# Cross-attention chunk loop re-pipelined: value product delayed by a second chunk, finishing stage split in two, denominator accumulation moved earlier

A Trainium2 kernel in raw Bass, reviewed for correctness before it was run.

## The reference

~~~python
import numpy as np
import jax
import jax.numpy as jnp
def _softmax(x, axis=-1):
    return jax.nn.softmax(x, axis=axis)
def _gelu(x):
    return jax.nn.gelu(x, approximate=True)
def _silu(x):
    return jax.nn.silu(x)
def _sigmoid(x):
    return jax.nn.sigmoid(x)
def _layernorm(x, axis=-1, eps=1e-05):
    m = jnp.mean(x, axis=axis, keepdims=True)
    v = jnp.var(x, axis=axis, keepdims=True)
    return (x - m) / jnp.sqrt(v + eps)
def _scatter_add(tgt, idx, src, axis=0):
    return tgt.at[idx].add(src)
def _segment_sum(src, seg, n):
    return jax.ops.segment_sum(src, seg, n)
kernel_name = 'mk_perceiver_d1_seqx_r2_e246e9'
def setup_inputs(seed: int=0):
    np.random.seed(seed)
    _w = jnp.asarray
    def _rec_inputs():
        import jax
        import jax.numpy as jnp
        _rk = jax.random.key(seed)
        x = 7.22e-05 + 1 * jax.random.normal(jax.random.fold_in(_rk, 1), (8, 64, 512), jnp.float32)
        _lenS = 64 - jax.random.randint(jax.random.fold_in(_rk, 7), (8,), 0, max(1, 64 // 4) + 1, jnp.int32)
        _lenS2 = 1601 - jax.random.randint(jax.random.fold_in(_rk, 8), (8,), 0, max(1, 1601 // 4) + 1, jnp.int32)
        _ctx_1024P = jax.random.normal(jax.random.fold_in(_rk, 11), (8, 16, 512), jnp.float32)
        _ctx_1024c = jax.random.dirichlet(jax.random.fold_in(_rk, 511), 0.3 * jnp.ones((16,), jnp.float32), (8, 1601))
        _ctx_1024t = jnp.einsum('bsk,bkd->bsd', _ctx_1024c, _ctx_1024P)
        _ctx_1024t = _ctx_1024t * jax.lax.rsqrt(jnp.mean(jnp.square(_ctx_1024t)) + 1e-12) * 0.953939
        ctx_1024 = 4.13588e-05 + 0.999923 * (_ctx_1024t + 0.3 * jax.random.normal(jax.random.fold_in(_rk, 611), (8, 1601, 512), jnp.float32))
        return (x, ctx_1024)
    x, ctx_1024 = _rec_inputs()
    def _L0_xattn_setup():
        import jax, jax.numpy as jnp
        import numpy as np
        B, SQ, SKV, E, H = (4, 1024, 1024, 512, 16)
        HD = E // H
        def stablemax(x):
            s = jnp.where(x >= 0, x + 1.0, 1.0 / (1.0 - x))
            return s / jnp.sum(s, axis=-1, keepdims=True)
        key = jax.random.key(seed)
        ks = jax.random.split(key, 6)
        scale = 1.0 / np.sqrt(E)
        return {'query': jax.random.normal(ks[0], (B, SQ, E), jnp.float32), 'key_value': jax.random.normal(ks[1], (B, SKV, E), jnp.float32), 'Wq': jax.random.normal(ks[2], (E, E), jnp.float32) * scale, 'bq': jnp.zeros((E,), jnp.float32), 'Wk': jax.random.normal(ks[3], (E, E), jnp.float32) * scale, 'bk': jnp.zeros((E,), jnp.float32), 'Wv': jax.random.normal(ks[4], (E, E), jnp.float32) * scale, 'bv': jnp.zeros((E,), jnp.float32), 'Wo': jax.random.normal(ks[5], (E, E), jnp.float32) * scale, 'bo': jnp.zeros((E,), jnp.float32)}
    _L0_xattn_all = _L0_xattn_setup()
    _L0_xattn_in = {k: v for k, v in _L0_xattn_all.items() if k in ('Wq', 'bq', 'Wk', 'bk', 'Wv', 'bv', 'Wo', 'bo')}
    del _L0_xattn_all
    def _L0_attn_setup():
        import jax, jax.numpy as jnp
        import numpy as np
        B, T, C = (4, 1024, 512)
        NQ, D = (8, C // 8)
        key = jax.random.key(seed)
        ks = jax.random.split(key, 6)
        s = 0.02
        return {'x': jax.random.normal(ks[0], (B, T, C), dtype=jnp.float32), 'Wk': jax.random.normal(ks[1], (C, D), dtype=jnp.float32) * s, 'Wv': jax.random.normal(ks[2], (C, D), dtype=jnp.float32) * s, 'Wq': jax.random.normal(ks[3], (NQ, C, D), dtype=jnp.float32) * s, 'Wp': jax.random.normal(ks[4], (NQ * D, C), dtype=jnp.float32) * s, 'bp': jnp.zeros((C,), dtype=jnp.float32)}
    _L0_attn_all = _L0_attn_setup()
    _L0_attn_in = {k: v for k, v in _L0_attn_all.items() if k in ('Wk', 'Wv', 'Wq', 'Wp', 'bp')}
    del _L0_attn_all
    def _L0_ffn_setup():
        import jax, jax.numpy as jnp
        import numpy as np
        D_MODEL = 512
        HIDDEN = 2048
        NUM_EXPERTS = 8
        TOP_K = 2
        NUM_SHARED = 2
        def _gelu(x):
            return jax.nn.gelu(x, approximate=False)
        key = jax.random.key(seed)
        ks = jax.random.split(key, 12)
        s = 0.02
        return {'x': jax.random.normal(ks[0], (2, 1024, D_MODEL), dtype=jnp.float32), 'rW': jax.random.normal(ks[1], (D_MODEL, NUM_EXPERTS), dtype=jnp.float32) * s, 'rb': jnp.zeros((NUM_EXPERTS,), dtype=jnp.float32), 'W1': jax.random.normal(ks[2], (NUM_EXPERTS, D_MODEL, HIDDEN), dtype=jnp.float32) * s, 'b1': jnp.zeros((NUM_EXPERTS, HIDDEN), dtype=jnp.float32), 'W2': jax.random.normal(ks[3], (NUM_EXPERTS, HIDDEN, D_MODEL), dtype=jnp.float32) * s, 'b2': jnp.zeros((NUM_EXPERTS, D_MODEL), dtype=jnp.float32), 'sW1': jax.random.normal(ks[4], (NUM_SHARED, D_MODEL, HIDDEN), dtype=jnp.float32) * s, 'sb1': jnp.zeros((NUM_SHARED, HIDDEN), dtype=jnp.float32), 'sW2': jax.random.normal(ks[5], (NUM_SHARED, HIDDEN, D_MODEL), dtype=jnp.float32) * s, 'sb2': jnp.zeros((NUM_SHARED, D_MODEL), dtype=jnp.float32)}
    _L0_ffn_all = _L0_ffn_setup()
    _L0_ffn_in = {k: v for k, v in _L0_ffn_all.items() if k in ('rW', 'rb', 'W1', 'b1', 'W2', 'b2', 'sW1', 'sb1', 'sW2', 'sb2')}
    del _L0_ffn_all
    return {'x': x, 'ctx_1024': ctx_1024, 'L0_xattn_Wq': _L0_xattn_in['Wq'], 'L0_xattn_bq': _L0_xattn_in['bq'], 'L0_xattn_Wk': _L0_xattn_in['Wk'], 'L0_xattn_bk': _L0_xattn_in['bk'], 'L0_xattn_Wv': _L0_xattn_in['Wv'], 'L0_xattn_bv': _L0_xattn_in['bv'], 'L0_xattn_Wo': _L0_xattn_in['Wo'], 'L0_xattn_bo': _L0_xattn_in['bo'], 'L0_attn_Wk': _L0_attn_in['Wk'], 'L0_attn_Wv': _L0_attn_in['Wv'], 'L0_attn_Wq': _L0_attn_in['Wq'], 'L0_attn_Wp': _L0_attn_in['Wp'], 'L0_attn_bp': _L0_attn_in['bp'], 'L0_ffn_rW': _L0_ffn_in['rW'], 'L0_ffn_rb': _L0_ffn_in['rb'], 'L0_ffn_W1': _L0_ffn_in['W1'], 'L0_ffn_b1': _L0_ffn_in['b1'], 'L0_ffn_W2': _L0_ffn_in['W2'], 'L0_ffn_b2': _L0_ffn_in['b2'], 'L0_ffn_sW1': _L0_ffn_in['sW1'], 'L0_ffn_sb1': _L0_ffn_in['sb1'], 'L0_ffn_sW2': _L0_ffn_in['sW2'], 'L0_ffn_sb2': _L0_ffn_in['sb2']}
def reference(x, ctx_1024, L0_xattn_Wq, L0_xattn_bq, L0_xattn_Wk, L0_xattn_bk, L0_xattn_Wv, L0_xattn_bv, L0_xattn_Wo, L0_xattn_bo, L0_attn_Wk, L0_attn_Wv, L0_attn_Wq, L0_attn_Wp, L0_attn_bp, L0_ffn_rW, L0_ffn_rb, L0_ffn_W1, L0_ffn_b1, L0_ffn_W2, L0_ffn_b2, L0_ffn_sW1, L0_ffn_sb1, L0_ffn_sW2, L0_ffn_sb2):
    import jax
    import jax.numpy as jnp
    def _L0_xattn_ref(query, key_value, Wq, bq, Wk, bk, Wv, bv, Wo, bo):
        import jax, jax.numpy as jnp
        import numpy as np
        B, SQ, SKV, E, H = (4, 1024, 1024, 512, 16)
        HD = E // H
        def stablemax(x):
            s = jnp.where(x >= 0, x + 1.0, 1.0 / (1.0 - x))
            return s / jnp.sum(s, axis=-1, keepdims=True)
        b = query.shape[0]
        q = query @ Wq.T + bq
        k = key_value @ Wk.T + bk
        v = key_value @ Wv.T + bv
        q = q.reshape(b, -1, H, HD).transpose(0, 2, 1, 3)
        k = k.reshape(b, -1, H, HD).transpose(0, 2, 1, 3)
        v = v.reshape(b, -1, H, HD).transpose(0, 2, 1, 3)
        scores = jnp.einsum('bhqd,bhkd->bhqk', q, k) / np.sqrt(HD).astype(np.float32)
        attn = stablemax(scores)
        context = jnp.einsum('bhqk,bhkd->bhqd', attn, v)
        context = context.transpose(0, 2, 1, 3).reshape(b, -1, E)
        return context @ Wo.T + bo
    def _L0_attn_ref(x, Wk, Wv, Wq, Wp, bp):
        import jax, jax.numpy as jnp
        import numpy as np
        B, T, C = (4, 1024, 512)
        NQ, D = (8, C // 8)
        b, t, c = x.shape
        scale = c ** (-0.5)
        k = x @ Wk
        v = x @ Wv
        q = jnp.einsum('btc,qcd->bqtd', x, Wq)
        wei = jnp.einsum('bqtd,bsd->bqts', q, k) * scale
        causal = jnp.tril(jnp.ones((t, t), dtype=bool))
        wei = jnp.where(causal, wei, -jnp.inf)
        wei = jax.nn.softmax(wei, axis=-1)
        out = jnp.einsum('bqts,bsd->btqd', wei, v)
        out = out.reshape(b, t, -1)
        return out @ Wp + bp
    def _L0_ffn_ref(x, rW, rb, W1, b1, W2, b2, sW1, sb1, sW2, sb2):
        import jax, jax.numpy as jnp
        import numpy as np
        D_MODEL = 512
        HIDDEN = 2048
        NUM_EXPERTS = 8
        TOP_K = 2
        NUM_SHARED = 2
        def _gelu(x):
            return jax.nn.gelu(x, approximate=False)
        B, L, D = x.shape
        xf = x.reshape(-1, D)
        sh = _gelu(jnp.einsum('td,sdh->sth', xf, sW1) + sb1[:, None, :])
        shared = jnp.einsum('sth,shd->std', sh, sW2) + sb2[:, None, :]
        shared = shared.mean(axis=0)
        gates = xf @ rW + rb
        topk_vals, topk_idx = jax.lax.top_k(gates, TOP_K)
        topk_probs = jax.nn.softmax(topk_vals, axis=-1)
        onehot = topk_idx[:, :, None] == jnp.arange(NUM_EXPERTS)[None, None, :]
        w = jnp.sum(topk_probs[:, :, None] * onehot, axis=1)
        h = _gelu(jnp.einsum('td,edh->eth', xf, W1) + b1[:, None, :])
        y = jnp.einsum('eth,ehd->etd', h, W2) + b2[:, None, :]
        moe = jnp.einsum('te,etd->td', w, y)
        return (shared + moe).reshape(B, L, D)
    x = x + _L0_xattn_ref(_layernorm(x, axis=-1), ctx_1024, L0_xattn_Wq, L0_xattn_bq, L0_xattn_Wk, L0_xattn_bk, L0_xattn_Wv, L0_xattn_bv, L0_xattn_Wo, L0_xattn_bo)
    x = x + _L0_attn_ref(_layernorm(x, axis=-1), L0_attn_Wk, L0_attn_Wv, L0_attn_Wq, L0_attn_Wp, L0_attn_bp)
    x = x + _L0_ffn_ref(_layernorm(x, axis=-1), L0_ffn_rW, L0_ffn_rb, L0_ffn_W1, L0_ffn_b1, L0_ffn_W2, L0_ffn_b2, L0_ffn_sW1, L0_ffn_sb1, L0_ffn_sW2, L0_ffn_sb2)
    return x
_drawn_inputs = setup_inputs
def setup_inputs(seed=0):
    import zlib
    import numpy as np
    out = dict(_drawn_inputs(seed))
    spreads = {'L0_xattn_bq': (0.0, 0.457),
     'L0_xattn_bk': (0.0, 2.0),
     'L0_xattn_bv': (0.0, 0.1),
     'L0_xattn_bo': (0.0, 0.1),
     'L0_attn_bp': (0.0, 0.1),
     'L0_ffn_rb': (0.0, 0.1),
     'L0_ffn_b1': (0.0, 0.1),
     'L0_ffn_b2': (0.0, 0.1),
     'L0_ffn_sb1': (0.0, 0.1),
     'L0_ffn_sb2': (0.0, 0.1)}
    factors = {'L0_attn_Wk': 8.0, 'L0_attn_Wq': 8.0}
    for name, (base, spread) in spreads.items():
        noise = np.random.default_rng([zlib.crc32(name.encode()), seed]).standard_normal(out[name].shape)
        drawn = base * np.exp(spread * noise) if base else spread * noise
        out[name] = jnp.asarray(drawn.astype(out[name].dtype))
    for name, factor in factors.items():
        out[name] = (out[name] * factor).astype(out[name].dtype)
    return out
~~~

## The kernel before

This version passed the check below.

Parts that the change does not touch are left out, as marked.

~~~python
from contextlib import ExitStack
import concourse.bass as bass
from concourse import mybir
F32 = mybir.dt.float32
F32R = mybir.dt.float32r
BF16 = mybir.dt.bfloat16
U32 = mybir.dt.uint32
I32 = mybir.dt.int32
ALU = mybir.AluOpType
ACT = mybir.ActivationFunctionType
AX = mybir.AxisListType
P = 128
D = 512
NB = 8
NQ = 64
SKV = 1601
PARTS = [(0, 256), (256, 256), (512, 256), (768, 256), (1024, 256), (1280, 321)]
NPT = len(PARTS)
WID = 322
EPS = 1e-5
XSCALE = float(32) ** -0.5
ASCALE = float(512) ** -0.5
NE = 8
HID = 2048
class Engine:
    def __init__(self, name, sem):
        self.name, self.sem, self.n, self.ops, self.seen = name, sem, 0, [], {}
    def wait(self, *marks):
        for m in marks:
            if m is None:
                continue
            sem, value = m
# ... lines 33 to 49 left out
    def emit(self, e, ops=None):
        for op in self.ops if ops is None else ops:
            if isinstance(op, tuple):
                with e.If(op[0]()):
# ... lines 54 to 64 left out
def build(nc, x, ctx0, ctx1, ctx2, ctx3, ctx4, ctx5, wq, bq, wk, bk, wv, bv, wo, bo, ak, av, aq, ap_, abp, rw, rb,
# ... lines 66 to 68 left out
    with st:
        def sb(name, shape, dt=F32):
            return st.enter_context(nc.sbuf_tensor(name, shape, dt))
        def sem(name):
            return st.enter_context(nc.semaphore(name))
        PE, DVE, AC, PL, SP = (Engine(n, sem("done_" + n)) for n in ("pe", "dve", "act", "pool", "sp"))
        def landing(name):
            return Landing(sem("load_" + name))
        bank = [st.enter_context(nc.psum_tensor(f"bank{i}", [P, 512], F32)) for i in range(8)]
        sc2 = None
        NR = 9
# ... lines 80 to 108 left out
        def sb1(name, shape, dt=F32):
            return part1.enter_context(nc.sbuf_tensor(name, shape, dt))
# ... lines 111 to 125 left out
        qbl = sb1("qbl", [P, 2, 4, 256], F32R)
        tt = sb1("tt", [P, 2, 1024])
        sh = sb1("sh", [P, 2, 1024], F32R)
        sl_ = sb1("sl", [P, 2, 1024], F32R)
        sel = sb1("sel", [P, 4, P])
        wkt = tt[:, :, :].rearrange("p a (c n) -> p (a c) n", c=2)
        wvt = qc
        dacc = xn[:, :, :].rearrange("p (a c) n -> p a (c n)", a=2)
        cU = xT[:, 0, :].rearrange("p (a g q) -> p a g q", a=2, g=4)
        rden = xT[:, 1, 0:256]
# ... lines 136 to 142 left out
        def load_ctx(i):
            b, s = divmod(i, NPT)
            n = PARTS[s][1]
            ctx_loaded[i] = c_ctx[i % 2].load(SP, ctxt[:, i % 2, 0:4 * n], ctxs[s][b])
# ... lines 147 to 195 left out
        def layernorm(src, srcs_ready, ident_ready, banks, bank_free, between=None):
            for t in range(4):
                DVE.wait(srcs_ready[t])
                m = DVE.mark(lambda e, t=t: e.bn_stats(stats[:, t, :], src[:, t, :]))
            DVE.wait(m)
            for t in range(4):
                m = DVE.mark(lambda e, t=t: e.bn_aggr(mv[:, t, :], stats[:, t, :]))
            AC.wait(m, m_eps)
            m = AC.mark(lambda e: e.activation(sd[:], mv[:, :, 1], ACT.Sqrt, bias=epsb[:, 0:1]))
            DVE.wait(m)
            m = DVE.mark(lambda e: e.reciprocal(rstd[:], sd[:]))
            DVE.wait(m)
            ms = []
            for t in range(4):
                ms.append(DVE.mark(lambda e, t=t: e.tensor_scalar(xn[:, t, :], src[:, t, :], mv[:, t, 0:1],
                                                                  rstd[:, t:t + 1], ALU.subtract, ALU.mult)))
            if between is not None:
                between()
            PE.wait(ident_ready)
            done = []
            for c in range(4):
                PE.wait(bank_free[c])
                for t in range(4):
                    PE.wait(ms[t])
                    f = lambda e, c=c, t=t: e.transpose(banks[c][:, t * P:(t + 1) * P],
                                                        xn[:, t, c * P:(c + 1) * P], ident[:])
                    if t == 3:
                        m = PE.mark(f)
                    else:
                        PE.do(f)
                E = (AC, DVE)[c % 2]
                E.wait(m)
                if E is AC:
                    done.append(E.mark(lambda e, c=c: e.copy(xT[:, c, :], banks[c][:])))
                else:
                    done.append(E.mark(lambda e, c=c: e.tensor_copy(xT[:, c, :], banks[c][:])))
            return done, ms
        def split(hi, lo, src, ready, E_lo):
            AC.wait(*ready)
            mh = AC.mark(lambda e: e.copy(hi, src))
            E_lo.wait(*ready, mh)
            ml_ = E_lo.mark(lambda e: e.tensor_tensor(lo, src, hi.bitcast(F32), ALU.subtract))
            return mh, ml_
        _, m_wks = split(wkh[:], wkl[:], wkt, [m_wk], DVE)
        cx_ready = {}
        cx_free = [None, None]
        def split_ctx(i):
            s, u = i % NPT, i % 2
            n = PARTS[s][1]
            src = ctxt[:, u, 0:4 * n].rearrange("p (c k) -> p c k", c=4)
            mh, ml_ = split(cxh[:, u, :, 0:n], cxl[:, u, :, 0:n], src,
                            [ctx_loaded[i], cx_free[u], m_pad], PL)
            cx_ready[i] = (mh, ml_)
            if i + 2 < NPT * NB:
                SP.wait(ml_)
                load_ctx(i + 2)
        pj = [bank[0], bank[1]]
        pj_free = [None, None]
        pj_n = [0]
        scb = [(bank[2], bank[3]), (bank[4], bank[5])]
        po = (bank[6], bank[7])
        kT_free = [None, None]
        vv_free = [None, None]
        k_ready, v_ready = {}, {}
        t_free = [None, None]
        sd_free = [None, None]
        dacc_m = [None]
        s_free = [None, None]
        def take_pj():
            i = pj_n[0] % 2
            pj_n[0] += 1
            return i
        def proj_steps(i):
            b, s = divmod(i, NPT)
            n = PARTS[s][1]
            u = i % 2
            nn_ = n + n % 2
            three = lambda h, l: ((h, 0), (h, 1), (l, 0))
            steps = []
            def kstep(g):
                def run():
                    j = take_pj()
                    PE.wait(pj_free[j], m_wks, *cx_ready[i])
                    for c in range(4):
                        for x_, (w_, lo_) in enumerate(three(wkh, wkl)):
                            mv_ = (cxh, cxl)[lo_]
                            f = lambda e, c=c, w_=w_, mv_=mv_, x_=x_: e.matmul(
                                pj[j][:, 0:nn_], w_[:, c, g * P:(g + 1) * P], mv_[:, u, c, 0:nn_],
                                start=(c == 0 and x_ == 0), stop=(c == 3 and x_ == 2))
                            m = PE.mark(f) if (c == 3 and x_ == 2) else PE.do(f)
                    AC.wait(m, kT_free[u], m_sm)
                    mh = AC.mark(lambda e: e.activation(kh[:, u, g, 0:n], pj[j][:, 0:n], ACT.Identity,
                                                        bias=bkt[:, g:g + 1]))
                    DVE.wait(mh, kT_free[u])
                    k_ready[i, g] = pj_free[j] = DVE.mark(lambda e: e.scalar_tensor_tensor(
                        kl[:, u, g, 0:n], pj[j][:, 0:n], bkt[:, g:g + 1], kh[:, u, g, 0:n].bitcast(F32),
                        ALU.add, ALU.subtract))
                return run
            def vstep(k):
                kn = min(P, n - k * P)
                def run():
                    j = take_pj()
                    PE.wait(pj_free[j], m_wvs, *cx_ready[i])
                    for c in range(4):
                        for x_, (w_, lo_) in enumerate(three(cxh, cxl)):
                            mv_ = (wvh, wvl)[lo_]
                            f = lambda e, c=c, w_=w_, mv_=mv_, x_=x_: e.matmul(
                                pj[j][0:kn, :], w_[:, u, c, k * P:k * P + kn], mv_[:, c, :],
                                start=(c == 0 and x_ == 0), stop=(c == 3 and x_ == 2))
                            m = PE.mark(f) if (c == 3 and x_ == 2) else PE.do(f)
                    if k == (n + P - 1) // P - 1:
                        cx_free[u] = m
                    AC.wait(m, vv_free[u])
                    mh = AC.mark(lambda e: e.copy(vh[0:kn, u, k, :], pj[j][0:kn, :]))
                    DVE.wait(mh, vv_free[u])
                    v_ready[i, k] = pj_free[j] = DVE.mark(lambda e: e.tensor_tensor(
                        vl[0:kn, u, k, :], pj[j][0:kn, :], vh[0:kn, u, k, :].bitcast(F32), ALU.subtract))
                return run
            return [kstep(g) for g in range(4)] + [vstep(k) for k in range((n + P - 1) // P)]
        chunks = [(b * NPT + s, k, min(P, PARTS[s][1] - k * P)) for b in range(NB) for s in range(NPT)
                  for k in range((PARTS[s][1] + P - 1) // P)]
        PER = len(chunks) // NB
        s_ready = {}
        qb_ready = {}
        qb_free = [None, None]
        def batch_queries(b):
            y = b % 2
            for h in range(4):
                r = slice(32 * h, 32 * h + 32)
                AC.wait(*q_done, m_q0, qb_free[y])
                mh = AC.mark(lambda e, h=h, r=r: e.copy(qbh[r, y, :, 64 * h:64 * h + 64],
                                                        qc[r, :, 64 * b:64 * b + 64]))
                DVE.wait(mh, qb_free[y], m_q0)
                m = DVE.mark(lambda e, h=h, r=r: e.tensor_tensor(
                    qbl[r, y, :, 64 * h:64 * h + 64], qc[r, :, 64 * b:64 * b + 64],
                    qbh[r, y, :, 64 * h:64 * h + 64].bitcast(F32), ALU.subtract))
            qb_ready[b] = (mh, m)
        def scores(n):
            i, k, kn = chunks[n]
            u, w, b = i % 2, n % 2, i // NPT
            lo, hi = scb[w]
            PE.wait(*sc_free[w], *qb_ready[b])
            for g in range(4):
                PE.wait(k_ready[i, g])
                tgt = (lo, hi)[g // 2][0:kn, 256 * (g % 2):256 * (g % 2) + 256]
                for x_, (k_, q_) in enumerate(((kh, qbh), (kh, qbl), (kl, qbh))):
                    f = lambda e, g=g, tgt=tgt, k_=k_, q_=q_, x_=x_: e.matmul(
                        tgt, k_[:, u, g, k * P:k * P + kn], q_[:, b % 2, g, :], start=(x_ == 0), stop=(x_ == 2))
                    m = PE.mark(f) if (g % 2 and x_ == 2) else PE.do(f)
                if g % 2:
                    hb = g // 2
                    r = slice(512 * hb, 512 * hb + 512)
                    pb_ = (lo, hi)[hb]
                    DVE.wait(m, t_free[w], sd_free[w])
                    mt = DVE.mark(lambda e, r=r, pb_=pb_: e.tensor_scalar(tt[0:kn, w, r], pb_[0:kn, :], -1.0, 0.0,
                                                                         ALU.mult, ALU.max))
            if n % PER == PER - 1:
                qb_free[b % 2] = m
            if k == (PARTS[i % NPT][1] + P - 1) // P - 1:
                kT_free[u] = m
            AC.wait(mt)
            ml = AC.mark(lambda e: e.activation(tt[0:kn, w, :], tt[0:kn, w, :], ACT.Ln, bias=1.0))
            AC.wait(ml)
            me = AC.mark(lambda e: e.activation(tt[0:kn, w, :], tt[0:kn, w, :], ACT.Exp, scale=-1.0))
            return n, me
        def finish(n, me):
            i, k, kn = chunks[n]
            w = n % 2
            DVE.wait(me)
            for hb in range(2):
                r = slice(512 * hb, 512 * hb + 512)
                pb_ = scb[w][hb]
                mm = DVE.mark(lambda e, r=r, pb_=pb_: e.scalar_tensor_tensor(
                    tt[0:kn, w, r], pb_[0:kn, :], 0.0, tt[0:kn, w, r], ALU.max, ALU.add))
                sc_free[w][hb] = mm
            DVE.wait(mm, s_free[w])
            mh = DVE.mark(lambda e: e.tensor_copy(sh[0:kn, w, :], tt[0:kn, w, :]))
            DVE.wait(mh)
            t_free[w] = s_ready[n] = DVE.mark(lambda e: e.tensor_tensor(
                sl_[0:kn, w, :], tt[0:kn, w, :], sh[0:kn, w, :].bitcast(F32), ALU.subtract))
        def pv(n):
            i, k, kn = chunks[n]
            u, w = i % 2, n % 2
            first, last = n % PER == 0, n % PER == PER - 1
            PE.wait(s_ready[n], v_ready[i, k])
            if first:
                PE.wait(*po_free)
            for g in range(4):
                for x_, (v_, s_) in enumerate(((vh, sh), (vh, sl_), (vl, sh))):
                    f = lambda e, g=g, v_=v_, s_=s_, x_=x_: e.matmul(
                        po[g // 2][:, 256 * (g % 2):256 * (g % 2) + 256],
                        v_[0:kn, u, k, g * P:(g + 1) * P], s_[0:kn, w, 256 * g:256 * g + 256],
                        start=(first and g % 2 == 0 and x_ == 0), stop=(last and g % 2 == 1 and x_ == 2),
                        skip_group_check=True)
                    m = PE.mark(f) if (g == 3 and x_ == 2) else PE.do(f)
            s_free[w] = m
            y = (n // PER) % 2
            PL.wait(s_ready[n], dacc_m[0])
            if first:
                PL.wait(dacc_free[y])
                dacc_m[0] = PL.mark(lambda e: e.tensor_copy(dacc[0:kn, y, :], tt[0:kn, w, :]))
            else:
                dacc_m[0] = PL.mark(lambda e: e.tensor_tensor(dacc[0:kn, y, :], dacc[0:kn, y, :], tt[0:kn, w, :],
                                                              ALU.add))
            sd_free[w] = dacc_m[0]
            if k == (PARTS[i % NPT][1] + P - 1) // P - 1:
                vv_free[u] = m
            return m
        x2_ready = [None] * 4
        def batch_out(b, m):
            y = b % 2
            md = dacc_m[0]
            for hb, E in ((0, DVE), (1, AC)):
                E.wait(m, cU_free[y])
                src = po[hb][:, :].rearrange("p (g h q) -> p g h q", g=2, h=4)
                for h in range(4):
                    r = slice(32 * h, 32 * h + 32)
                    cp = (lambda e, o, i_: e.copy(o, i_)) if E is AC else (lambda e, o, i_: e.tensor_copy(o, i_))
                    f = lambda e, cp=cp, r=r, h=h, src=src, hb=hb: cp(e, cU[r, y, 2 * hb:2 * hb + 2, :],
                                                                      src[r, :, h, :])
                    mm = E.mark(f)
                po_free[hb] = mm
            def tail():
                j = take_pj()
                PE.wait(pj_free[j], md, m_sel)
                dv = dacc[:, y, :].rearrange("p (g h q) -> p g h q", g=4, h=4)
                for h in range(4):
                    f = lambda e, h=h: e.matmul(pj[j][:, 0:256], sel[:, h, :], dv[:, :, h, :],
                                                start=(h == 0), stop=(h == 3))
                    m = PE.mark(f) if h == 3 else PE.do(f)
                dacc_free[y] = m
                DVE.wait(m, cT_free[0] if y == 0 else None)
                pj_free[j] = m = DVE.mark(lambda e: e.reciprocal(rden, pj[j][:, 0:256]))
                DVE.wait(m, *po_free_of)
                m = DVE.mark(lambda e: e.tensor_tensor(cU[:, y, :, :], cU[:, y, :, :],
                                                       rden.rearrange("p (g q) -> p g q", g=4), ALU.mult))
                DVE.wait(m, m_sm)
                m = DVE.mark(lambda e: e.tensor_tensor(cT[:, :, 64 * y:64 * y + 64], cU[:, y, :, :], bvt[:],
                                                       ALU.add))
                cU_free[y] = m
                return m
            def tail2(m):
                if b % 2:
                    t = b // 2
                    i2 = take_pj()
                    PE.wait(pj_free[i2], m, m_wo)
                    for kk in range(4):
                        f = lambda e, kk=kk: e.matmul(pj[i2][:], cT[:, kk, :], wot[:, kk, :],
                                                      start=(kk == 0), stop=(kk == 3))
                        mo = PE.mark(f) if kk == 3 else PE.do(f)
                    cT_free[0] = mo
                    DVE.wait(mo, m_xr)
                    x2_ready[t] = pj_free[i2] = DVE.mark(lambda e: e.tensor_tensor(
                        xres[:, t, :], pj[i2][:], xres[:, t, :], ALU.add))
            po_free_of = list(po_free)
            tail = (tail, tail2)
            return tail
        split_ctx(0)
        first_steps = proj_steps(0)
        m_wvs = None
        def first_keys():
            nonlocal m_wvs
            for _ in range(4):
                first_steps.pop(0)()
            _, m_wvs = split(wvh[:], wvl[:], wvt[:], [m_wv], DVE)
        ln1, _ = layernorm(xres, [m_x] * 4, m_id, bank[2:6], [None] * 4, first_keys)
        split_ctx(1)
        for st_ in first_steps:
            st_()
        DVE.wait(m_sm)
        m_bqs = DVE.mark(lambda e: e.tensor_scalar(bqs[:], bqt[:], XSCALE, None, ALU.mult))
        AC.wait(m_bqs, m_wvs)
        AC.do(lambda e: e.preload_act_table_set("natural_log_exp_and_others"))
        PE.wait(m_wq)
        q_done = []
        for g in range(4):
            bk_ = bank[(6, 7, 2, 3)[g]]
            if g > 1:
                PE.wait(ln1[g - 2])
            for c in range(4):
                PE.wait(ln1[c])
                f = lambda e, g=g, c=c, bk_=bk_: e.matmul(bk_[:], wqt[:, c, g * P:(g + 1) * P], xT[:, c, :],
                                                          start=(c == 0), stop=(c == 3))
                m = PE.mark(f) if c == 3 else PE.do(f)
            AC.wait(m)
            q_done.append(AC.mark(lambda e, g=g, bk_=bk_: e.activation(qc[:, g, :], bk_[:], ACT.Identity,
                                                                      bias=bqs[:, g:g + 1], scale=XSCALE)))
        m_xT1 = m
        SP.wait(m)
        m_wo = c_wo.load(SP, wot[:], wo)
        for t in range(4):
            m_xr = DVE.mark(lambda e, t=t: e.tensor_tensor(xres[:, t, :], xres[:, t, :], bot[:], ALU.add))
        batch_queries(0)
        po_free = [q_done[0], q_done[1]]
        sc_free = [[q_done[2], q_done[3]], [ln1[2], ln1[3]]]
        dacc_free = [m_xT1, m_xT1]
        cU_free = [m_xT1, m_xT1]
        cT_free = [m_xT1]
        nparts = NPT * NB
        tail = mt_ = None
        prev = None
        nn = 0
        for i in range(nparts):
            steps = proj_steps(i + 1) if i + 1 < nparts else []
            nk = (PARTS[i % NPT][1] + P - 1) // P
            for k in range(nk):
                take = (len(steps) + nk - k - 1) // (nk - k)
                now = scores(nn)
                if k == 1 and i + 2 < nparts:
                    split_ctx(i + 2)
                if nn % PER == 8 and i // NPT + 1 < NB:
                    batch_queries(i // NPT + 1)
                if prev is not None:
                    finish(*prev)
                for _ in range(take):
                    steps.pop(0)()
                if tail is not None and nn % PER == 2:
                    mt_ = tail[0]()
                if tail is not None and nn % PER == 4:
                    tail[1](mt_)
                    tail = None
                if prev is not None:
                    m = pv(prev[0])
                    if prev[0] % PER == PER - 1:
                        tail = batch_out(chunks[prev[0]][0] // NPT, m)
                prev = now
                nn += 1
        finish(*prev)
        m = pv(prev[0])
        tail = batch_out(NB - 1, m)
        tail[1](tail[0]())
        part1.close()
        NBLK = 15
        regs = {}
        p1_end = x2_ready[3]
        ln2, _ = layernorm(xres, x2_ready, m_id, bank[2:6], [sc_free[0][0], sc_free[0][1], sc_free[1][0], sc_free[1][1]])
        ring = sb("ring", [P, NR, 2048])
        ring_land = [landing(f"ring{i}") for i in range(NR)]
        ring_free = {}
        units = [("s", e, q, kind) for e in (8, 9) for q in range(4) for kind in (0, 1)]
        units += [("r", k, q, kind) for k in range(NBLK) for kind in (0, 1) for q in range(4)]
        number = {u: n for n, u in enumerate(units)}
        loaded = {}
        def load_unit(u):
            n = number[u]
            what, k, q, kind = u
            SP.wait(ring_free[units[n - NR]] if n >= NR else p1_end)
            src = (w1, w2)[kind]
            land = ring_land[n % NR]
            if what == "s":
                loaded[u] = land.load(SP, ring[:, n % NR, :], src[k, q])
            else:
                land.n += 16
                SP.do(lambda e: e.dma_start(ring[:, n % NR, :], src[regs["e", k], q]).then_inc(land.sem, 16))
                loaded[u] = (land.sem, land.n)
        part2 = ExitStack()
        def sb2(name, shape, dt=F32):
            return part2.enter_context(nc.sbuf_tensor(name, shape, dt))
        aqt = sb2("aqt", [P, 4, D])
        apt = sb2("apt", [P, 4, D])
        K2 = sb2("K2", [64, D])[:]
        Q2 = sb2("Q2", [64, 4096])[:]
        V2 = sb2("V2", [P, 4, P])[:]
        sm = sb2("sm", [P, 2048])[:]
        pT = sb2("pT", [P, 2048])[:]
        oT = sb2("oT", [P, 2048])[:]
        SP.wait(p1_end)
        c_aw.load(SP, aqt[:], aq)
        m_aw = c_aw.load(SP, apt[:], ap_)
        for u in units[:NR]:
            load_unit(u)
        mx = sb2("mx", [P, 32])
        rs = sb2("rs", [P, 32])
        PE.wait(m_aw, m_sm)
        last_pe = m
        PE.wait(pj_free[0])
        for c in range(4):
            PE.wait(ln2[c])
            f = lambda e, c=c: e.matmul(bank[0][0:64, :], akt[:, c, :], xT[:, c, :], start=(c == 0), stop=(c == 3))
            m = PE.mark(f) if c == 3 else PE.do(f)
        AC.wait(m)
        mk2 = AC.mark(lambda e: e.copy(K2, bank[0][0:64, :]))
        Q2v = Q2.rearrange("p (b h t) -> p b h t", h=8, b=8)
        bfree = {2: ln2[0], 3: ln2[1], 4: ln2[2], 5: ln2[3], 6: po_free[0], 7: po_free[1]}
        mq2 = [None] * 8
        for h in range(8):
            bi = 2 + h % 6
            PE.wait(bfree[bi])
            for c in range(4):
                f = lambda e, c=c, h=h, bi=bi: e.matmul(bank[bi][0:64, :], aqt[:, c, 64 * h:64 * h + 64], xT[:, c, :],
                                                        start=(c == 0), stop=(c == 3))
                m = PE.mark(f) if c == 3 else PE.do(f)
            E = (AC, DVE)[h % 2]
            E.wait(m)
            dst = Q2v[:, :, h, :]
            src = bank[bi][0:64, :].rearrange("p (b t) -> p b t", b=8)
            if E is AC:
                mq2[h] = bfree[bi] = E.mark(lambda e, dst=dst, src=src: e.copy(dst, src))
            else:
# ... lines 595 to 622 left out
        for bp in range(4):
# ... lines 624 to 627 left out
            m = bfree[2 + bp] = DVE.mark(lambda e, sl=sl, ps=ps: e.scalar_tensor_tensor(
                sl, ps, ASCALE, mask[:].unsqueeze(1).to_broadcast([P, 8, 64]), ALU.mult, ALU.add))
            DVE.wait(m)
            m = DVE.mark(lambda e, sl=sl, a8=a8: e.tensor_reduce(mx[:, a8], sl, AX.X, ALU.max))
# ... lines 632 to 637 left out
        for bp in range(4):
            sl = sm[:, 512 * bp:512 * bp + 512].rearrange("p (a s) -> p a s", s=64)
            a8 = slice(8 * bp, 8 * bp + 8)
            DVE.wait(mp_[bp])
            m = DVE.mark(lambda e, sl=sl, a8=a8: e.tensor_reduce(rs[:, a8], sl, AX.X, ALU.add))
            DVE.wait(m)
            m = DVE.mark(lambda e, a8=a8: e.reciprocal(rs[:, a8], rs[:, a8]))
# ... lines 645 to 663 left out
        for b in range(8):
# ... lines 665 to 669 left out
            E = (DVE, AC)[b % 2]
            E.wait(m)
            pv4 = bank[bi][:].rearrange("p (h x t) -> p h x t", h=4, x=2)
            for h2 in range(2):
                q = slice(64 * h2, 64 * h2 + 64)
                dst, src = oTv[q, :, 64 * b:64 * b + 64], pv4[q, :, h2, :]
                if E is AC:
                    m = E.mark(lambda e, dst=dst, src=src: e.copy(dst, src))
                else:
# ... lines 679 to 682 left out
        for t in range(4):
            m = DVE.mark(lambda e, t=t: e.tensor_tensor(xres[:, t, :], xres[:, t, :], bpt[:], ALU.add))
        DVE.wait(m)
        for t in range(4):
# ... lines 687 to 692 left out
            DVE.wait(m)
            m = DVE.mark(lambda e, t=t, bi=bi: e.tensor_tensor(xres[:, t, :], bank[bi][:], xres[:, t, :], ALU.add))
            bfree[bi] = m
            x3_ready.append(m)
# ... lines 697 to 700 left out
        G = sb("G", [P, 2, 4, P])
        GA = xT[:, 0, :].rearrange("p (t k) -> p t k", t=4)
        GB = xT[:, 1, :].rearrange("p (t k) -> p t k", t=4)
# ... lines 704 to 727 left out
        def sb3(name, shape, dt=F32):
            return part3.enter_context(nc.sbuf_tensor(name, shape, dt))
# ... lines 730 to 770 left out
        def route1():
            b_free2 = dve(lambda e: e.tensor_tensor(gates[:], bank[2][:, 0:32].rearrange("p (t e) -> p t e", t=4),
                                                    rbt[:].unsqueeze(1).to_broadcast([P, 4, 8]), ALU.add), m_gates)
            for t in range(4):
                dve(lambda e, t=t: e.max(top[:, t, :], gates[:, t, :]))
# ... lines 776 to 781 left out
            for n_ in range(2):
                dve(lambda e, n_=n_: e.tensor_tensor(oh[:, n_, :, :], iota8[:].unsqueeze(1).to_broadcast([P, 4, 8]),
                                                     tif[:, :, n_:n_ + 1].to_broadcast([P, 4, 8]), ALU.is_equal))
            m_sel8 = dve(lambda e: e.tensor_tensor(sel8[:], oh[:, 0, :, :], oh[:, 1, :, :], ALU.add))
            dve(lambda e: e.tensor_scalar(pr[:, :, 2], pr[:, :, 1], 1.0, None, ALU.add), me)
            dve(lambda e: e.reciprocal(pr[:, :, 2], pr[:, :, 2]))
            dve(lambda e: e.tensor_tensor(pr[:, :, 3], pr[:, :, 2], pr[:, :, 1], ALU.mult))
# ... lines 789 to 791 left out
            dve(lambda e: e.memset(wts[:], 0.5))
            m_w = dve(lambda e: e.tensor_tensor(wts[:, :, 0:8], ohw[:, 0, :, :], ohw[:, 1, :, :], ALU.add))
            PE.wait(m_sel8, b_free2, m_io)
            for t in range(4):
# ... lines 796 to 804 left out
        def route2(m_pos, m_w):
# ... lines 806 to 813 left out
            for n_ in range(3):
                dve(lambda e, n_=n_: e.scalar_tensor_tensor(nbk[:, (n_ + 1) % 2, :], cnt[:], 128.0 * (n_ + 1),
                                                            nbk[:, n_ % 2, :], ALU.is_gt, ALU.add))
            src = nbk[:, 1, :]
            for n_, d in enumerate((1, 2, 4)):
                dve(lambda e, n_=n_, d=d, src=src: e.tensor_copy(ends[:, n_, 0:d], src[:, 0:d]))
                dve(lambda e, n_=n_, d=d, src=src: e.tensor_tensor(ends[:, n_, d:8], src[:, d:8], src[:, 0:8 - d],
                                                                   ALU.add))
                src = ends[:, n_, :]
            end = ends[:, 2, :]
            dve(lambda e: e.tensor_tensor(kcmp[:], kio[:], end.unsqueeze(1).to_broadcast([P, 15, 8]), ALU.is_ge))
            dve(lambda e: e.tensor_reduce(kexp[:, 0:15], kcmp[:], AX.X, ALU.add))
            dve(lambda e: e.tensor_scalar(kexp[:, 0:15], kexp[:, 0:15], 7.0, None, ALU.min))
            dve(lambda e: e.tensor_copy(kexp[:, 15:16], end[:, 7:8]))
            m_int = dve(lambda e: e.tensor_copy(kint[:], kexp[:]))
            dve(lambda e: e.tensor_tensor(base[:], end, nbk[:, 1, :], ALU.subtract))
            m_b2 = dve(lambda e: e.scalar_tensor_tensor(gsl[:], base[:].unsqueeze(1).to_broadcast([P, 4, 8]), 128.0,
                                                        bank[2][:, 0:32].rearrange("p (t e) -> p t e", t=4),
                                                        ALU.mult, ALU.add))
            dve(lambda e: e.tensor_tensor(gse[:], oh[:], gsl[:].unsqueeze(1).to_broadcast([P, 2, 4, 8]), ALU.mult))
            dve(lambda e: e.tensor_reduce(gs[:], gse[:], AX.X, ALU.add))
            for E in (SP, PE, AC, DVE):
                E.wait(m_int)
# ... lines 837 to 844 left out
        def build_G(k):
            y = k % 2
            dve(lambda e: e.tensor_scalar(gsk[:, y, :, :], gs[:], -128.0 * k, None, ALU.add))
            io = iota128[:].unsqueeze(1).to_broadcast([P, 4, P])
            for n_, X in ((0, GA), (1, GB)):
                dve(lambda e, n_=n_, X=X: e.tensor_tensor(X, io, gsk[:, y, n_, :].unsqueeze(2).to_broadcast(
                    [P, 4, P]), ALU.is_equal), gw_used[0])
            mg = dve(lambda e: e.tensor_tensor(G[:, y, :, :], GA, GB, ALU.add), G_free[y])
            for n_, X in ((0, GA), (1, GB)):
                dve(lambda e, n_=n_, X=X: e.tensor_tensor(X, X, pr[:, :, 2 + n_:3 + n_].to_broadcast(
                    [P, 4, P]), ALU.mult))
            mw = dve(lambda e: e.tensor_tensor(GA, GA, GB, ALU.add))
            g_marks[k] = (mg, mw)
        gw_used = [m_gates]
        def gather(k):
# ... lines 860 to 862 left out
            for c in range(4):
                for t in range(4):
                    f = lambda e, c=c, t=t: e.matmul(bank[3][:, P * c:P * c + P], xn[:, t, P * c:P * c + P],
                                                     G[:, y, t, :], start=(t == 0), stop=(t == 3))
                    m = PE.mark(f) if (c == 3 and t == 3) else PE.do(f)
            G_free[y] = m
            DVE.wait(m, xg_free[y])
# ... lines 870 to 921 left out
        def down(n):
# ... lines 923 to 929 left out
            for t in range(4):
                for k_, (h_, w_) in enumerate(((hh, wsh), (hh, wsl), (hl, wsh))):
                    f = lambda e, t=t, k_=k_, h_=h_, w_=w_: e.matmul(
                        bank[4 + t][:], h_[:, r_, P * t:P * t + P], w_[:, un % 3, 512 * jj:512 * jj + 512],
                        start=(n == 0 and k_ == 0), stop=(n == 31 and k_ == 2))
                    m = PE.mark(f) if k_ == 2 else PE.do(f)
                if n == 31:
# ... lines 937 to 945 left out
        LAG = 3
        for n in range(32 + LAG):
# ... lines 948 to 953 left out
            if n == 6:
                bank3_free[0] = m_wT
                gather(0)
                turn(0)
            if d1 is not None and nsplit - 3 in ws_free:
                split_unit(nsplit)
                nsplit += 1
            d2 = down(n - LAG) if n >= LAG else None
            while nsplit < 16 and nsplit - 3 in ws_free:
                split_unit(nsplit)
                nsplit += 1
        xr_done = []
        for t in range(4):
            DVE.wait(y_done[t])
            xr_done.append(DVE.mark(lambda e, t=t: e.scalar_tensor_tensor(xres[:, t, :], bank[4 + t][:], 0.5,
                                                                          xres[:, t, :], ALU.mult, ALU.add)))
            PE.wait(xr_done[t], m_wT)
            PE.do(lambda e, t=t: e.matmul(bank[4 + t][:], wT[:, P * t:P * t + P], b2t[:], start=True, stop=True,
# ... lines 972 to 979 left out
        def routed(k):
# ... lines 981 to 984 left out
            for q in range(4):
# ... lines 986 to 989 left out
                for jj in range(4):
                    for c in range(4):
                        f = lambda e, jj=jj, c=c, un=un, b_=b_: e.matmul(
                            bank[b_][:, P * jj:P * jj + P],
                            ring[:, un % NR, 512 * c + P * jj:512 * c + P * jj + P], xg[:, y, c, :],
                            start=(c == 0), stop=(c == 3))
                        m = PE.mark(f) if (jj == 3 and c == 3) else PE.do(f)
                ring_free[u] = m
                AC.wait(m, ht_free[y], (b1_land[k].sem, 16))
# ... lines 999 to 1048 left out
        for t in range(4):
            DVE.do(lambda e, t=t: e.tensor_tensor(xres[:, t, :], bank[4 + t][:], xres[:, t, :],
                                                  ALU.add).then_inc(s_fin, 1))
        c_out = landing("out")
        for t in range(4):
# ... lines 1054 to 1062 left out
def kernel(**inputs):
# ... lines 1064 to 1070 left out
    def spread(v):
        return c(np.broadcast_to(v.reshape(1, -1), (P, v.size)))
    ctxT = a["ctx_1024"].transpose(0, 2, 1).reshape(NB, 4, P, SKV).transpose(0, 2, 1, 3)
    arrays = {"x": c(a["x"].reshape(4, P, D).transpose(1, 0, 2))}
    for i, (k0, n) in enumerate(PARTS):
        arrays[f"ctx{i}"] = c(ctxT[:, :, :, k0:k0 + n]).reshape(NB, P, 4 * n)
    arrays["wq"] = rows(a["L0_xattn_Wq"].T)
    arrays["bq"] = c(a["L0_xattn_bq"].reshape(4, P).T)
# ... lines 1079 to 1099 left out
    args = {k: nc.dram_tensor("in_" + k, v.shape, mybir.dt.from_np(v.dtype), kind="ExternalInput").ap()
            for k, v in arrays.items()}
    o = nc.dram_tensor("out_0", (4, P, D), F32, kind="ExternalOutput").ap()
    build(nc, out=o, **args)
    r = run(nc, [{"in_" + k: v for k, v in arrays.items()}], core_ids=[0])
    return r.results[0]["out_0"].reshape(NB, NQ, D)
~~~

## The change

The change deepens the software pipeline of the cross-attention phase. The value product for chunk `n - 2` is now issued beside the scores of chunk `n`, so TensorE need not wait for the newest hi/lo split. The finishing work on VectorE is cut into `finish` (merging the two score branches) and `finish2` (the hi/lo split), with projection steps interleaved between them. The GpSimd denominator accumulation starts as soon as the merged scores exist, and `dacc_of` records its mark per batch. Two extra trips of one flat loop drain the pipeline.

~~~diff
--- before.py
+++ after.py
@@ -259,8 +259,9 @@
         k_ready, v_ready = {}, {}
         t_free = [None, None]
         sd_free = [None, None]
         dacc_m = [None]
+        dacc_of = {}
         s_free = [None, None]
         def take_pj():
             i = pj_n[0] % 2
             pj_n[0] += 1
@@ -367,9 +368,22 @@
                 pb_ = scb[w][hb]
                 mm = DVE.mark(lambda e, r=r, pb_=pb_: e.scalar_tensor_tensor(
                     tt[0:kn, w, r], pb_[0:kn, :], 0.0, tt[0:kn, w, r], ALU.max, ALU.add))
                 sc_free[w][hb] = mm
-            DVE.wait(mm, s_free[w])
+            b, y, first = i // NPT, (i // NPT) % 2, n % PER == 0
+            PL.wait(mm, dacc_m[0])
+            if first:
+                PL.wait(dacc_free[y])
+                dacc_m[0] = PL.mark(lambda e: e.tensor_copy(dacc[0:kn, y, :], tt[0:kn, w, :]))
+            else:
+                dacc_m[0] = PL.mark(lambda e: e.tensor_tensor(dacc[0:kn, y, :], dacc[0:kn, y, :], tt[0:kn, w, :],
+                                                              ALU.add))
+            sd_free[w] = dacc_m[0]
+            dacc_of[b] = dacc_m[0]
+        def finish2(n):
+            i, k, kn = chunks[n]
+            w = n % 2
+            DVE.wait(s_free[w])
             mh = DVE.mark(lambda e: e.tensor_copy(sh[0:kn, w, :], tt[0:kn, w, :]))
             DVE.wait(mh)
             t_free[w] = s_ready[n] = DVE.mark(lambda e: e.tensor_tensor(
                 sl_[0:kn, w, :], tt[0:kn, w, :], sh[0:kn, w, :].bitcast(F32), ALU.subtract))
@@ -388,24 +402,15 @@
                         start=(first and g % 2 == 0 and x_ == 0), stop=(last and g % 2 == 1 and x_ == 2),
                         skip_group_check=True)
                     m = PE.mark(f) if (g == 3 and x_ == 2) else PE.do(f)
             s_free[w] = m
-            y = (n // PER) % 2
-            PL.wait(s_ready[n], dacc_m[0])
-            if first:
-                PL.wait(dacc_free[y])
-                dacc_m[0] = PL.mark(lambda e: e.tensor_copy(dacc[0:kn, y, :], tt[0:kn, w, :]))
-            else:
-                dacc_m[0] = PL.mark(lambda e: e.tensor_tensor(dacc[0:kn, y, :], dacc[0:kn, y, :], tt[0:kn, w, :],
-                                                              ALU.add))
-            sd_free[w] = dacc_m[0]
             if k == (PARTS[i % NPT][1] + P - 1) // P - 1:
                 vv_free[u] = m
             return m
         x2_ready = [None] * 4
         def batch_out(b, m):
             y = b % 2
-            md = dacc_m[0]
+            md = dacc_of[b]
             for hb, E in ((0, DVE), (1, AC)):
                 E.wait(m, cU_free[y])
                 src = po[hb][:, :].rearrange("p (g h q) -> p g h q", g=2, h=4)
                 for h in range(4):
@@ -492,39 +497,45 @@
         cU_free = [m_xT1, m_xT1]
         cT_free = [m_xT1]
         nparts = NPT * NB
         tail = mt_ = None
-        prev = None
-        nn = 0
-        for i in range(nparts):
-            steps = proj_steps(i + 1) if i + 1 < nparts else []
+        late = None
+        steps = []
+        nchunks = len(chunks)
+        for n in range(nchunks + 2):
+            i, k, _ = chunks[n] if n < nchunks else (nparts - 1, 2, 0)
             nk = (PARTS[i % NPT][1] + P - 1) // P
-            for k in range(nk):
+            if n < nchunks:
+                if k == 0:
+                    steps = proj_steps(i + 1) if i + 1 < nparts else []
                 take = (len(steps) + nk - k - 1) // (nk - k)
-                now = scores(nn)
+                now = scores(n)
                 if k == 1 and i + 2 < nparts:
                     split_ctx(i + 2)
-                if nn % PER == 8 and i // NPT + 1 < NB:
+                if n % PER == 8 and i // NPT + 1 < NB:
                     batch_queries(i // NPT + 1)
-                if prev is not None:
-                    finish(*prev)
-                for _ in range(take):
-                    steps.pop(0)()
-                if tail is not None and nn % PER == 2:
-                    mt_ = tail[0]()
-                if tail is not None and nn % PER == 4:
-                    tail[1](mt_)
-                    tail = None
-                if prev is not None:
-                    m = pv(prev[0])
-                    if prev[0] % PER == PER - 1:
-                        tail = batch_out(chunks[prev[0]][0] // NPT, m)
-                prev = now
-                nn += 1
-        finish(*prev)
-        m = pv(prev[0])
-        tail = batch_out(NB - 1, m)
-        tail[1](tail[0]())
+            else:
+                take, now = 0, None
+            if n >= 2:
+                m = pv(n - 2)
+                if (n - 2) % PER == PER - 1:
+                    tail = batch_out(chunks[n - 2][0] // NPT, m)
+            if take:
+                steps.pop(0)()
+            if late is not None:
+                finish(*late)
+            if take > 1:
+                steps.pop(0)()
+            if late is not None:
+                finish2(late[0])
+            for _ in range(take - 2):
+                steps.pop(0)()
+            if tail is not None and (n % PER == 3 or n >= nchunks):
+                mt_ = tail[0]()
+            if tail is not None and (n % PER == 5 or n >= nchunks):
+                tail[1](mt_)
+                tail = None
+            late = now
         part1.close()
         NBLK = 15
         regs = {}
         p1_end = x2_ready[3]
~~~

## The check

The check is the build for the chip, then a run in the instruction-level simulator with its race detector on. The run must end, and the outputs must be finite and agree with the reference within bounds. The ways it can end:

A. it passes
B. a data race: two accesses to the same memory (SBUF, PSUM or DRAM) that nothing orders, a PSUM bank conflict among them
C. a semaphore race: a wait that different increments can meet, or an increment or clear that is not ordered with a wait and can change what the wait sees
D. deadlock or hang: instructions wait on each other for ever, whether the build finds the cycle, the simulator stops, or the run times out
E. NaN or inf turns up in an output or on the way
F. wrong values: finite, but they differ from the reference by more than the check allows
G. a read of memory that was never written or still holds another tile's data, or an access out of bounds
H. the build refuses the kernel: no space, an operand or instruction that the hardware rules do not allow, or a check of the builder such as low-precision accumulation
I. the chip stops the program with an error

## The review, before the run

**Deadlock.** In the changed chunk loop, every wait takes a mark that was created earlier in emission order, and each engine runs its list in order. A cycle therefore cannot form there.

**Drain.** There are 13 chunks per batch and 104 in all.
- At n=104, `late` is chunk 103, so it is finished there. At n=105, `pv(103)`, `batch_out` and both tails run.
- In the last part `steps` is empty and `take` is 0, so nothing pops from an empty list.

**`vh`/`vl` reuse with the longer lag.** With nk=2, `take` is 3 and 3 (or 4 and 3), so value steps fall only at k=1. With nk=3 it is 2, 2, 2, so they fall at k=2. The `pv` of the last chunk two parts back is issued at the top of trip k=1, before those steps. `vv_free[u]` is therefore current.

**`sh`/`sl_`.** `finish2(n-1)` waits on `s_free[w]`, set by `pv(n-3)` one trip earlier. This is safe against overwriting.

**Score banks.** `sc_free[w]` is set in `finish` one trip before `scores` needs it. Safe.

**`po` banks.** `batch_out` runs at n%13==1, and the next batch's first `pv` at n%13==2 behind `po_free`. Safe.

**`dacc`.**
- GpSimd waits on `mm` and on its own previous mark.
- The tail waits on `dacc_of[b]`, set at n%13==0 and read at 3.
- The next batch uses the other half, behind `dacc_free[y]`. Safe.

**`tt` overwritten by `scores(n)`.** It waits on `t_free[w]` (sl_ done) and `sd_free[w]` (GpSimd done), both set in trip n-1. GpSimd and VectorE only read `tt` concurrently. Safe.

**`tt` between `finish` and `finish2`.** This place deserves the least trust. `finish` writes `tt[0:kn, w, ...]` in place with two `scalar_tensor_tensor` instructions on VectorE, the last marked `mm`. `finish2` then reads the same bytes on VectorE: `e.tensor_copy(sh[0:kn, w, :], tt[0:kn, w, :])`.

The old line between them was `DVE.wait(mm, s_free[w])`. The new one is `DVE.wait(s_free[w])`. The wait on `mm` survives only on GpSimd, as `PL.wait(mm, dacc_m[0])`, which does nothing for VectorE.

Does another wait cover it?
- `s_free[w]` comes from `pv(n-3)` and is older than `mm`. For the first two chunks it is `None`.
- A projection step may sit between the two halves. Its VectorE waits are `DVE.wait(mh, kT_free[u])` or `DVE.wait(mh, vv_free[u])`.
- That `mh` rests on a TensorE group waiting for `pj_free[j]` and context marks, all older than `mm`.
- At n=1, chunk 0 has only value step 0 in between, and no wait reaches `mm`.
- For chunks 100 to 103 `take` is 0, so the copy follows the writer directly.

The VectorE page of the Trainium skill says the pipeline drain does not make a same-engine read-after-write safe, and that a consumer can see the tail of the previous output stale. An intervening VectorE instruction hid this in those measurements, but it is no semaphore edge, and the last part has none.

The visible code fences its other same-engine dependences: `AC.wait(ml)` between Ln and Exp, `DVE.wait(mh)` before `sl_`, and `t_free[w]` for a VectorE write after a VectorE read. The race detector should therefore find the `tt` write and the `sh` copy unordered on the first chunk. The later `sl_` read waits on `mh`, whose increment follows `mm`, so the copy is the exposed access.

**Numerics, shapes, dtypes.** Operands and operations are unchanged. If the simulator executes VectorE in order, the values are right and only the ordering is missing.

**Chances.** A 10%, B 84%, C 1%, D 1%, E 0.5%, F 2%, G 0.5%, H 0.5%, I 0.5%.

Forecast: B

## The result

The version failed with a data race.

~~~text
RaceCondition: Single-core race (core 0)
READ(tt) without proper synchronization with prior op WRITE(tt) which is DVE instruction #49, but this READ is only synchronized with DVE instructions through #47.
Prior Instruction I-9757 : DVE TensorScalarPtr out=[dt.float32@tt_set:[[2048, 128], [1, 512]]] in=[dt.float32@bank2_set:[[512, 128], [1, 512]], 0, dt.float32@tt_set:[[2048, 128], [1, 512]]] op0=AluOpType.max reverse0=False op1=AluOpType.add reverse1=False apply_transpose=False is_tensor_scalar_addr=False is_scalar_tensor_tensor=True is_tensor_tensor_scan=False negate_second_output=False  update:S[done_dve]++1
Current Instruction I-9761 : DVE TensorCopy out=[dt.float32r@sh_set:[[2048, 128], [1, 1024]]] in=[dt.float32@tt_set:[[2048, 128], [1, 1024]]]  update:S[done_dve]++1
~~~

## The repair

A later version passed the same check. Against the failing version:

~~~diff
--- before.py
+++ after.py
@@ -376,19 +376,19 @@
                 dacc_m[0] = PL.mark(lambda e: e.tensor_copy(dacc[0:kn, y, :], tt[0:kn, w, :]))
             else:
                 dacc_m[0] = PL.mark(lambda e: e.tensor_tensor(dacc[0:kn, y, :], dacc[0:kn, y, :], tt[0:kn, w, :],
                                                               ALU.add))
             sd_free[w] = dacc_m[0]
             dacc_of[b] = dacc_m[0]
         def finish2(n):
             i, k, kn = chunks[n]
             w = n % 2
-            DVE.wait(s_free[w])
+            DVE.wait(s_free[w], sc_free[w][1])
             mh = DVE.mark(lambda e: e.tensor_copy(sh[0:kn, w, :], tt[0:kn, w, :]))
             DVE.wait(mh)
             t_free[w] = s_ready[n] = DVE.mark(lambda e: e.tensor_tensor(
                 sl_[0:kn, w, :], tt[0:kn, w, :], sh[0:kn, w, :].bitcast(F32), ALU.subtract))
         def pv(n):
             i, k, kn = chunks[n]
             u, w = i % 2, n % 2
             first, last = n % PER == 0, n % PER == PER - 1
             PE.wait(s_ready[n], v_ready[i, k])
~~~

## Why

**The fault.** `finish` writes `tt[0:kn, w, r]` twice on VectorE, once for each half `hb`, and keeps the second mark as `mm`. `finish2` then reads both halves on the same engine with `e.tensor_copy(sh[0:kn, w, :], tt[0:kn, w, :])`. Before the change, one line stood between them: `DVE.wait(mm, s_free[w])`. The change splits that line. `s_free[w]` goes to `finish2` as `DVE.wait(s_free[w])`, and `mm` goes to `PL.wait(mm, dacc_m[0])`, which holds GpSimd. Its copy in `sc_free[w]` is waited for by TensorE in `scores`. VectorE no longer waits for its own write before the copy.

**Which instance the tool names.** The prior write reads `bank2_set`, so it is `hb = 0` of an even chunk (`scb[0]` is `(bank[2], bank[3])`). The visible VectorE marks can be counted up to that write for chunk 0:

- The `wk` split gives 1, the layernorm statistics and normalisation 13, four key steps 4, the `wv` split 1, two transpose copies 2 and two value steps 2. That is 23.
- `m_bqs` gives 1, the four `xres` adds 4 and `batch_queries(0)` 4. That is 32.
- `scores(0)` gives 2 and three key steps give 3. That is 37.
- In trip n=1, `scores(1)` gives 2 (39), key step 3 gives 1 (40), and the write is the 41st.

The next `bank2` write, for chunk 2, is at least the 59th. Left-out code can only add to these counts. If the tool numbers VectorE instructions in order, #49 is therefore chunk 0 in trip n=1, with about eight more instructions in left-out lines.

**Why "through #47".** With #49 as the first write, #48 is key step 3's `kl` write and #47 is the second `tensor_scalar` of `scores(1)`. ScalarE waited for that instruction (`AC.wait(mt)`) before its Ln and Exp. Key step 3 and value step 0 then put their `mh` behind these on ScalarE, and VectorE waits for `mh`. VectorE's proven knowledge of itself therefore ends at #47.

Nothing newer reaches it. In this trip `s_free[0]` is still `None`, because `pv(0)` comes in trip n=2, so `DVE.wait(s_free[w])` waits for nothing. The second half's write is just as unordered; the message names the first.

**The repair.** The only changed line is `DVE.wait(s_free[w], sc_free[w][1])`. In the loop `finish(n)` sets `sc_free[w][1]` to the `hb = 1` mark just before `finish2(n)` reads it in the same trip, and no other code in between sets it. That mark is the lost `mm`. Waiting for it also covers the earlier `hb = 0` write, because both increment `done_dve` in order.

This is a cure. It restores the edge from producer to consumer that the split dropped, for every chunk including the drain trips. It cannot deadlock, since the waited instruction is earlier in the same queue. The rest of the change stands untouched in the version that passed: the earlier GpSimd accumulation, the `pv` delay and `dacc_of`.

**Not settled.** The result printed is this one race report; no comparison of the failing version's numbers is shown. The exact place of the extra instructions lies in left-out lines.

## On a chip

It could do harm: the VectorE page of the Trainium skill reports, from trn2 measurements, that a copy right after its producer with no semaphore can read the producer's last columns stale. The reported pair has a value step's VectorE instruction in between, which hid the effect in those measurements. For chunks 100 to 103, however, `take` is 0 and the copy follows the second write directly, so stale columns could reach `sh`; this was not run on a chip.

## The review in hindsight

The review was right and named the exact pair. The deciding step was to compare `DVE.wait(mm, s_free[w])` with `DVE.wait(s_free[w])` and to note that `PL.wait(mm, dacc_m[0])` "does nothing for VectorE". It then looked for another wait that might cover the copy and found that `s_free[w]` is `None` for the first two chunks.

One link was thin. It said the projection step's `mh` rests on TensorE marks "all older than `mm`", but left out that `mh` also sits behind ScalarE's `AC.wait(mt)` from `scores(1)`. That path is the one that brings VectorE up to #47. It is still older than the two `tt` writes, so the conclusion holds.

## What to carry to other kernels

When one function is split in two, take each mark in the old wait line and find which engine waits for it afterwards. A mark handed to another engine's wait orders that engine; it orders the first engine only if that one later waits for something the other engine did after its wait. A write and a later read of the same bytes on VectorE need a semaphore wait or an explicit drain between them although the queue is in order, and a wait that passes through other engines covers only the marks that its chain of waits reaches and those before them. Check the first trips, where marks are still `None`, and the last trips, where no other work may separate the two instructions.
